# A change to a kernel

A Trainium2 kernel in raw Bass. Each change is traced through the code before it is run; then its result is given, and at the end why.

## The inputs

From the reference program:

~~~python
kernel_name = 'mk_seq_postln_d1_jaxref_r4_98ecc4'
~~~

The reference program's inputs, by name, type and shape:

~~~text
L0_attn_hidden: float32 [8, 512, 512]
L0_attn_time_decay: float32 [512]
L0_attn_time_first: float32 [512]
L0_attn_time_mix_key: float32 [1, 1, 512]
L0_attn_time_mix_value: float32 [1, 1, 512]
L0_attn_time_mix_receptance: float32 [1, 1, 512]
L0_attn_Wk: float32 [512, 512]
L0_attn_Wv: float32 [512, 512]
L0_attn_Wr: float32 [512, 512]
L0_attn_Wo: float32 [512, 512]
L0_ffn_router_w: float32 [8, 512]
L0_ffn_down_w: float32 [8, 16, 512]
L0_ffn_up_w: float32 [8, 512, 16]
~~~

## The kernel

This version passes the check below. Parts that the changes do not touch are left out, as marked.

~~~python
# ... lines 1 to 3 stand in the diff
F32 = mybir.dt.float32
F32R = mybir.dt.float32r
ALU = mybir.AluOpType
ACT = mybir.ActivationFunctionType
AX = mybir.AxisListType
NB, T, H = 8, 512, 512
C = H // 128
NT = T // 128
E, I = 8, 16
EI = E * I
HD = EI + E
U = NB * C
NEG = -1e38
# ... lines 17 to 22 stand in the diff
        def sb(name, shape, dt=F32):
            return ctx.enter_context(nc.sbuf_tensor(name, shape, dt))
        def bank(name, n=1):
            return ctx.enter_context(nc.psum_tensor(name, [128, 512 * n], F32))
        def sem(name):
            return ctx.enter_context(nc.semaphore(name))
        WKH, WKL = sb("WKH", [128, C, H], F32R), sb("WKL", [128, C, H], F32R)
        WVH, WVL = sb("WVH", [128, C, H], F32R), sb("WVL", [128, C, H], F32R)
        WRH, WRL = sb("WRH", [128, C, H], F32R), sb("WRL", [128, C, H], F32R)
        WO = sb("WO", [128, C, H])
        DR = sb("DR", [128, C, HD])
        UP = sb("UP", [128, H])
# ... lines 35 to 41 stand in the diff
        KT = [sb(f"KT{i}", [128, T]) for i in range(NKT)]
        KH, KL = sb("KH", [128, C, T], F32R), sb("KL", [128, C, T], F32R)
# ... lines 44 to 53 stand in the diff
        AGT = sb("AGT", [128, T])
        GS = sb("GS", [128, 3, NT * E])
        GM = sb("GM", [128, 3, NT])
        ST, MV = sb("ST", [128, NT, 6]), sb("MV", [128, NT, 2])
# ... lines 58 to 74 stand in the diff
        spare = EX[1][:, :, :].rearrange("p a t -> p (a t)")
        def step_of(t):
# ... lines 77 to 80 left out
        class Part:
            def __init__(self, k):
# ... lines 83 to 89 stand in the diff
                self.s1, self.s2 = (x[:, i, EI * lo:EI * hi] for i in range(2))
                self.gt, self.eq = (x[:, 2, o + E * E * lo:o + E * E * hi] for o in (0, 256))
# ... lines 92 to 106 stand in the diff
            n = t % NT
            o = HD * (n % 2) + (0 if t // NT == LAST else 512 * (n // 2))
            return PARTS[step_of(t)].hidden_at[:, o:o + HD]
        def up_at(t):
            b, n = divmod(t, NT)
            if b == LAST:
                return (PX[0][:, :], PX[1][:, :], PY[:, 0:512], PY[:, 512:1024])[n]
            return PX[(n + 1) % 2][:, :]
# ... lines 115 to 122 stand in the diff
        SLOTS = range(U)
        def unit(u):
            return 0 <= u < U
        def batch(b):
            return 0 <= b < NB
        @block.sync
        def _(eng):
            def load_xt(b, c):
                if b:
                    eng.wait_ge(q["kt"], 3 * C * (b - 1) + 2 * C + c + 1)
                eng.dma_start(XT[:, c, 1:T + 1], xt[b, 128 * c:128 * c + 128, :]).then_inc(q[f"xt{c}"], 16)
# ... lines 134 to 138 left out
            def store(b, n):
                eng.wait_ge(q["nrm2"], NT * b + n + 1)
                eng.dma_start(out[b, 128 * n:128 * n + 128, :], XN[b % 2][:, n, :]).then_inc(q[f"out{n}"], 16)
            def load_w(dst, src, s):
                eng.dma_start(dst[:, :, :], src.rearrange("(c p) n -> p c n", p=128)).then_inc(q[s], 16)
            eng.dma_start(VEC[:, :, :], vec).then_inc(q["vec"], 16)
# ... lines 145 to 155 left out
            for i in range(2):
                eng.wait_ge(q["lw"], i + 2)
# ... lines 158 to 172 left out
        def _(eng):
            def whole(dst, stage, u, which):
                o = slice(128 * u, 128 * u + 128)
                eng.wait_ge(q[f"ws{which}"], 16)
                for c in range(C):
# ... lines 178 to 215 stand in the diff
                if n == 0:
# ... lines 217 to 225 stand in the diff
                for c in range(C):
                    last = eng.matmul(projected_at(t), RW[(C * b + c) % NRW][:, 128 * n:128 * n + 128], WO[:, c, :],
                                      start=(c == 0), stop=(c == C - 1))
                last.then_inc(q["wo_"], 1)
            def turn(t):
                b, n = divmod(t, NT)
                if t == 0:
                    eng.wait_ge(q["idn"], 1)
# ... lines 234 to 241 left out
                for c in range(C):
                    last = eng.transpose(x_turned_at(t)[:, 128 * c:128 * c + 128],
                                         XN[b % 2][:, n, 128 * c:128 * c + 128], IDN[:, :])
                last.then_inc(q["tr"], 1)
            def hidden(t):
# ... lines 247 to 254 left out
                for c in range(C):
                    last = eng.matmul(hidden_at(t), turned_x(b)[:, c, 128 * n:128 * n + 128], DR[:, c, :],
                                      start=(c == 0), stop=(c == C - 1))
                last.then_inc(q["h"], 1)
            def ffn_turn(k):
                p = PARTS[k]
                eng.wait_ge(q["agd"], k + 1)
                if p.b == LAST:
                    eng.wait_ge(q["res"], NT * LAST + 3 + k - LAST)
                for n in range(p.n):
                    o = slice(128 * n, 128 * n + 128)
                    last = eng.transpose(p.turned_at[:, o], p.s2[:, o], IDN[:, :])
                last.then_inc(q["agt"], 1)
# ... lines 268 to 281 left out
            eng.wait_ge(q["z0"], 1)
            for _ in range(5):
                eng.matmul(PY[:, 0:512], RW[0][:, 0:128], RW[0][:, :], start=True, stop=True)
            for s in SLOTS:
# ... lines 286 to 293 stand in the diff
                            turn(t2 + n + 2)
                        hidden(t2 + n)
                if j == 3 and one:
# ... lines 297 to 304 stand in the diff
                if j == 1 and two:
                    turn(t2)
# ... lines 307 to 316 stand in the diff
                    ffn_up(t2)
                    ffn_up(t2 + 1)
            t5, t6, t7 = (NT * (LAST - i) for i in (2, 1, 0))
# ... lines 320 to 328 left out
        def _(eng):
            eng.preload_act_table_set(TABLES)
# ... lines 331 to 383 stand in the diff
            def normalise(b, n):
                eng.wait_ge(q["nm"], 2 * b + n // 2 + 1)
                act("nrm", XN[b % 2][:, n, :], XN[b % 2][:, n, :], ACT.Identity,
                    bias=NM1[:, n:n + 1], scale=RS1[:, n:n + 1])
            def squares(b, i):
                eng.wait_ge(q["mu2"], 2 * b + i + 1)
                eng.wait_ge(q["agt"], min(b + 1, LAST))
                eng.wait_ge(q["lv2"], b)
                if b == LAST:
                    eng.wait_ge(q["sq2"], NT * b)
                for n in (2 * i, 2 * i + 1):
                    act("sq2", X1T[:, n, :], XN[b % 2][:, n, :], ACT.Square, bias=MU2[:, n:n + 1],
                        accum_out=SQ[:, n:n + 1])
            def rstd2(k):
# ... lines 398 to 404 stand in the diff
            def turned(t):
                b, n = divmod(t, NT)
                eng.wait_ge(q["tr"], t + 1)
                if n == 0:
                    if b == LAST:
                        eng.wait_ge(q["lo"], 3 * C * NB)
                    else:
                        eng.wait_ge(q["agt"], b)
                act("x1t", turned_x(b)[:, :, 128 * n:128 * n + 128],
                    x_turned_at(t).rearrange("p (c t) -> p c t", c=C), ACT.Copy)
            def ffn_copy(k):
# ... lines 416 to 419 left out
                a = p.n // 2
                act("hc", p.hs.rearrange("p (a n) h -> p a (n h)", a=a),
# ... lines 422 to 440 stand in the diff
                eng.wait_ge(q["up_"], NT * min(k, LAST))
                act("agc", p.agt, p.turned_at, ACT.Copy)
            eng.wait_ge(q["vec"], 16)
            act("etd", NTD, VEC[:, 0, :], ACT.Exp)
            for i, (stage, high) in enumerate(((X1T, WKH), (XN[0], WVH), (XN[1], WRH))):
# ... lines 446 to 449 left out
                act("hw", high[:, :, :], stage[:, :, :], ACT.Copy)
                highs(0, i)
# ... lines 452 to 494 stand in the diff
                    ffn_mid(b - 2)
# ... lines 496 to 503 stand in the diff
                          (turned, t7), (turned, t7 + 1), (ffn_mid, LAST - 1), (ffn_out, LAST - 1), (ffn_copy, LAST),
                          (rstd, LAST, 1), (normalise, LAST, 2), (ffn_in, LAST), (turned, t7 + 2), (turned, t7 + 3),
# ... lines 506 to 511 left out
        def _(eng):
            def scan_max(u):
# ... lines 514 to 572 stand in the diff
                    i = C * (2 * b + which) + c
                    if i >= 2 * C + NKT:
                        eng.wait_ge(q["lo"], C * (3 * ((i - NKT) // (2 * C))) + (i - NKT) % (2 * C) + 1)
                eng.scalar_tensor_tensor(out=full(b, which, c), in0=D[:, c, :], scalar=VEC[:, 2 + which, c:c + 1],
                                         in1=XT[:, c, 0:T], op0=ALU.mult, op1=ALU.add).then_inc(q["kt"], 1)
# ... lines 578 to 580 left out
            def residual(t):
# ... lines 582 to 585 left out
                eng.tensor_tensor(xn, xn, projected_at(t), ALU.add).then_inc(q["res"], 1)
            def stats(t):
                b, n = divmod(t, NT)
                eng.wait_ge(q["res"], t + 1)
                eng.bn_stats(ST[:, n, :], XN[b % 2][:, n, :]).then_inc(q["st"], 1)
            def moments(t):
                b, n = divmod(t, NT)
                eng.wait_ge(q["st"], t + 1)
                eng.wait_ge(q["lv"], 2 * b)
                eng.bn_aggr(MV[:, n, :], ST[:, n, :]).then_inc(q["ag"], 1)
            def offsets(b, i):
# ... lines 597 to 600 left out
                eng.scalar_tensor_tensor(out=NM1[:, o], in0=MV[:, o, 0], scalar=-1.0, in1=RS1[:, o],
                                         op0=ALU.mult, op1=ALU.mult).then_inc(q["nm"], 1)
            def residual2(t):
# ... lines 604 to 610 left out
            def mean2(b, i):
# ... lines 612 to 615 left out
            def offsets2(k):
# ... lines 617 to 624 left out
            def gate_max(k):
# ... lines 626 to 628 left out
            def gate_less(k):
# ... lines 630 to 633 left out
            def gate_top(k):
# ... lines 635 to 637 left out
                gt, eq = (g.rearrange("p (n e f) -> p n e f", n=p.n, e=E) for g in (p.gt, p.eq))
                tri = TRI[:, :].rearrange("p (e f) -> p e f", e=E).unsqueeze(1).to_broadcast([128, p.n, E, E])
                def total():
                    eng.wait_ge(q["gx"], k + 1)
                    eng.tensor_reduce(p.gm[1], p.tiled(p.gs[0]), AX.X, ALU.add).then_inc(q["gs"], 1)
                def inverse():
                    eng.wait_ge(q["gs"], k + 1)
                    eng.reciprocal(p.gm[2], p.gm[1]).then_inc(q["gr"], 1)
                def weights():
# ... lines 647 to 649 left out
                def equal():
                    eng.wait_ge(q["gw"], k + 1)
                    eng.tensor_tensor(eq, pick(2), pick(3), ALU.is_equal).then_inc(q["ge"], 1)
                def greater():
                    eng.tensor_tensor(gt, pick(2), pick(3), ALU.is_gt).then_inc(q["gt"], 1)
                def earlier():
# ... lines 656 to 658 left out
                    eng.tensor_tensor(eq, eq, tri, ALU.mult).then_inc(q["gq"], 1)
                def ahead():
                    eng.wait_ge(q["gq"], k + 1)
                    eng.wait_ge(q["gt"], k + 1)
                    eng.tensor_tensor(p.gt, p.gt, p.eq, ALU.add).then_inc(q["ga"], 1)
                def rank():
                    eng.wait_ge(q["ga"], k + 1)
                    eng.tensor_reduce(p.tiled(p.gs[2]), gt, AX.X, ALU.add).then_inc(q["gk"], 1)
                def top():
                    eng.wait_ge(q["gk"], k + 1)
# ... lines 669 to 683 stand in the diff
                eng.wait_ge(q["gg"], k + 1)
                a, o = (s.rearrange("p (n i) -> p n i", i=I) for s in (p.s1, p.s2))
                eng.tensor_tensor(o, a, p.gs[2].unsqueeze(2).to_broadcast([128, p.n * E, I]), ALU.mult)\
                   .then_inc(q["agd"], 1)
            def slot(s):
# ... lines 689 to 744 stand in the diff
            scan_max(0)
            lead(0)
            mixes(0, 2)
            def low_weights(i):
                stage, high, low = stages[i]
                eng.wait_ge(q["hw"], i + 1)
                eng.tensor_tensor(low[:, :, :], stage[:, :, :], high[:, :, :].bitcast(F32), ALU.subtract)\
                   .then_inc(q["lw"], 1)
# ... lines 753 to 758 left out
                    f(*a)
            t5, t6, t7 = (NT * (LAST - i) for i in (2, 1, 0))
# ... lines 761 to 780 stand in the diff
                f(*a)
        @block.gpsimd
        def _(eng):
            def difference(b, c):
                if b == 0 and c == 0:
                    eng.wait_ge(q["cm"], 1)
                eng.wait_ge(q[f"xt{c}"], 16 * (b + 1))
                if b == 1:
                    eng.wait_ge(q["r"], 2)
                if b:
                    eng.wait_ge(q["lo"], 3 * C * (b - 1) + 2 * C + c + 1)
                eng.tensor_tensor(D[:, c, :], XT[:, c, 1:T + 1], XT[:, c, 0:T], ALU.subtract).then_inc(q["d"], 1)
            def lows(b, which, chunks=range(C)):
                hi, lo = ((KH, KL), (VH, VL), (RH, RL))[which]
                for c in chunks:
                    i = C * (3 * b + which) + c
                    eng.wait_ge(q["hi"], i + 1)
# ... lines 798 to 813 stand in the diff
                eng.tensor_scalar(xn, xn, RS1[:, n:n + 1], NM1[:, n:n + 1], ALU.mult, ALU.add)\
                   .then_inc(q["nrp"], 1)
            def normalise2(k):
# ... lines 817 to 822 left out
            eng.memset(XT[:, :, 0:1], 0.0).then_inc(q["cm"], 1)
            eng.memset(IDN[:, :], 0.0).then_inc(q["cm"], 1)
            eng.wait_ge(q["cm"], 2)
            eng.affine_select(out=IDN[:, :], in_=IDN[:, :], compare_op=ALU.not_equal, fill=1.0, base=0,
                              pattern=[[-1, 128]], channel_multiplier=1).then_inc(q["idn"], 1)
            for c in range(C):
                difference(0, c)
            lows(0, 0)
            lows(0, 1)
# ... lines 832 to 840 stand in the diff
                if j == 1 and batch(b - 3):
# ... lines 842 to 850 stand in the diff
                if j in (1, 2) and batch(b + 1):
                    difference(b + 1, 2 * j - 2)
# ... lines 853 to 859 stand in the diff
def kernel(L0_attn_hidden, L0_attn_time_decay, L0_attn_time_first, L0_attn_time_mix_key,
           L0_attn_time_mix_value, L0_attn_time_mix_receptance, L0_attn_Wk, L0_attn_Wv, L0_attn_Wr,
# ... lines 862 to 889 left out
~~~

## The check

Each version is built for the chip and then run in the instruction-level simulator with its race detector on. The run must end, and the outputs must be finite and agree with the reference within bounds. A version can fail by a data race, a semaphore race, a deadlock, NaN or inf, wrong values, a read of memory that it has not written, or a refusal by the build. The simulator fills memory that was never written with NaN and refuses most reads of bytes that still belong to an earlier tile.

## Change 1, to the kernel above

~~~diff
--- before.py
+++ after.py
@@ -1,3 +1,4 @@
+import math
 from contextlib import ExitStack
 import concourse.bass as bass
 from concourse import mybir
@@ -17,6 +18,11 @@
 EPS = 1e-5
 NKT = 3
 NRW = 7
+LEAD = 24.0
+TAIL = 60.0
+MID = 20.0
+E_TAIL = math.exp(-TAIL)
+E_BACK = math.exp(MID - TAIL)
 TABLES = "natural_log_exp_and_others"
 def rwkv_moe_postln(nc, x, xt, vec, wk, wv, wr, wo, dr, up, tri, out):
     with ExitStack() as ctx:
@@ -35,7 +41,7 @@
         IDN = sb("IDN", [128, 128])
         TRI = sb("TRI", [128, E * E])
         VEC = sb("VEC", [128, 5, C])
-        CST = sb("CST", [128, 6, C])
+        CST = sb("CST", [128, 4, C])
         XT = sb("XT", [128, C, T + 1])
         XN = [sb(f"XN{i}", [128, NT, H]) for i in range(2)]
         D = sb("D", [128, C, T])
@@ -44,10 +50,10 @@
         VH, VL = sb("VH", [128, C, T], F32R), sb("VL", [128, C, T], F32R)
         RH, RL = sb("RH", [128, C, T], F32R), sb("RL", [128, C, T], F32R)
         M = sb("M", [128, T + 1])
-        EX = [sb(f"EX{i}", [128, 4, T]) for i in range(2)]
+        EX = [sb(f"EX{i}", [128, 2, T]) for i in range(2)]
         NUM, DEN = sb("NUM", [128, T + 1]), sb("DEN", [128, T + 1])
-        TT = [sb(f"TT{i}", [128, T]) for i in range(2)]
-        NN = [sb(f"NN{i}", [128, T]) for i in range(2)]
+        NU, DQ = sb("NU", [128, T]), sb("DQ", [128, T])
+        SCR = sb("SCR", [128, C, T])
         RW = [sb(f"RW{i}", [128, T]) for i in range(NRW)]
         X1T = sb("X1T", [128, C, T])
         HS = sb("HS", [128, NT, HD])
@@ -58,17 +64,16 @@
         SUM, SQ, MU2 = sb("SUM", [128, NT]), sb("SQ", [128, NT]), sb("MU2", [128, NT])
         LV1, RS1, NM1 = sb("LV1", [128, NT]), sb("RS1", [128, NT]), sb("NM1", [128, NT])
         LV2, RS2, NM2 = sb("LV2", [128, NT]), sb("RS2", [128, NT]), sb("NM2", [128, NT])
-        PK, PR = bank("PK"), bank("PR")
-        PV = [bank("PV0"), bank("PV1")]
+        PK = [bank("PK0"), bank("PK1")]
+        PV, PR = bank("PV"), bank("PR")
         PY = bank("PY", 2)
         PX = [bank("PX0"), bank("PX1")]
-        TD, TF, NTD, CC, NCC = (CST[:, i, :] for i in range(5))
-        ONE, EPC = CST[:, 5, 0:1], CST[:, 5, 1:2]
+        TD, NTD, CC, QB = (CST[:, i, :] for i in range(4))
         def full(b, which, c):
             if which == 2:
                 return D[:, c, :]
             if b == 0:
-                return (TT + NN)[c][:, :] if which else EX[1][:, c, :]
+                return RW[1 + c][:, :] if which else SCR[:, c, :]
             return KT[(C * (2 * b + which) + c) % NKT][:, :]
         LAST = NB - 1
         STEPS = [(b, 0, NT) for b in range(LAST)] + [(LAST, 0, NT // 2), (LAST, NT // 2, NT)]
@@ -83,7 +88,7 @@
                 self.b, lo, hi = STEPS[k]
                 self.tiles, self.n = range(lo, hi), hi - lo
                 tail = self.b == LAST
-                x = EX[0] if tail else X1T
+                x = SCR if tail else X1T
                 hs = spare[:, 0:NT * HD].rearrange("p (n h) -> p n h", n=NT) if tail else HS
                 gs = spare[:, 640:736].rearrange("p (i e) -> p i e", i=3) if tail else GS
                 gm = spare[:, 768:780].rearrange("p (i n) -> p i n", i=3) if tail else GM
@@ -92,15 +97,15 @@
                 self.hs = hs[:, lo:hi, :]
                 self.gs = [gs[:, i, E * lo:E * hi] for i in range(3)]
                 self.gm = [gm[:, i, lo:hi] for i in range(3)]
-                self.agt = (TT[0] if tail else AGT)[:, 128 * lo:128 * hi]
-                self.hidden_at = (PK, PR)[lo // 2] if tail else PY
-                self.turned_at = (PV[lo // 2] if tail else PX[0])[:, 0:128 * (hi - lo)]
+                self.agt = (DQ if tail else AGT)[:, 128 * lo:128 * hi]
+                self.hidden_at = (PK[0], PR)[lo // 2] if tail else PY
+                self.turned_at = ((PV, PK[1])[lo // 2] if tail else PX[0])[:, 0:128 * (hi - lo)]
             def tiled(self, a):
                 return a.rearrange("p (n h) -> p n h", n=self.n)
         PARTS = [Part(k) for k in range(len(STEPS))]
         def projected_at(t):
             b, n = divmod(t, NT)
-            return (PK, PR, PV[0], PV[1])[n][:, :] if b == LAST else PY[:, 512 * (t % 2):512 * (t % 2) + 512]
+            return (PK[0], PR, PV, PK[1])[n][:, :] if b == LAST else PY[:, 512 * (t % 2):512 * (t % 2) + 512]
         def x_turned_at(t):
             return PY[:, 512 * (t % 2):512 * (t % 2) + 512] if t // NT == LAST else PX[t % 2][:, :]
         def hidden_at(t):
@@ -115,8 +120,8 @@
         def sems(names):
             return {n: sem("s_" + n) for n in names.split()}
         q = sems("vec ws0 ws1 ws2 wo dr up tri out0 out1 out2 out3 xt0 xt1 xt2 xt3 xn0 xn1 xn2 xn3 xm0 xm1 xm2 xm3 "
-                 "cst cm idn etd td cc hw lw z0 z1 "
-                 "d kt hi lo k v r m w rl ex1 ex2 den p dd num a bb c e ab n t g ln q f rw "
+                 "cm idn etd td cc hw lw z0 "
+                 "d kt hi lo k v r kc vc rc m w rl eb ea eq den p num bb c e rr t g ln f rw "
                  "wo_ res st ag lv rs nm nrm nrp tr x1t h hc gx gm gd gr gs gw gt ge gq ga gk gg "
                  "sa se sl sn sq sg sh agd agt agc up_ res2 mu2 sq2 lv2 rs2 nm2 nrm2")
         block = ctx.enter_context(nc.Block())
@@ -178,38 +183,37 @@
                     eng.wait_ge(q["kt"], C * which + c + 1)
                     last = eng.matmul(dst[:, :], stage[:, c, o], full(0, which, c), start=(c == 0), stop=(c == C - 1))
                 return last
-            def split(dst, weights, high, low, u, which):
+            def split(dst, weights, high, low, u, which, freed):
                 b, j = divmod(u, C)
                 o = slice(128 * j, 128 * j + 128)
                 wh, wl = weights
                 first = j == 0 if b else u == 1 + which // 2
                 if first and b == 0:
                     eng.wait_ge(q["hw"], which + 1)
-                if first:
-                    eng.wait_ge(q["hi"], C * (3 * b + which + 1))
-                for c in range(C):
-                    eng.matmul(dst[:, :], wh[:, c, o], high[:, c, :], start=(c == 0), stop=False)
-                if first and b == 0:
                     eng.wait_ge(q["lw"], which + 1)
                 for c in range(C):
+                    if first:
+                        eng.wait_ge(q["hi"], C * (3 * b + which) + c + 1)
+                    eng.matmul(dst[:, :], wh[:, c, o], high[:, c, :], start=(c == 0), stop=False)
                     eng.matmul(dst[:, :], wl[:, c, o], high[:, c, :], start=False, stop=False)
-                if first:
-                    eng.wait_ge(q["lo"], C * (3 * b + which + 1))
-                for c in range(C):
+                    if first:
+                        eng.wait_ge(q["lo"], C * (3 * b + which) + c + 1)
                     last = eng.matmul(dst[:, :], wh[:, c, o], low[:, c, :], start=False, stop=(c == C - 1))
+                    if j == C - 1 and c < C - 1:
+                        last.then_inc(q[freed], 1)
                 return last
             def key(u):
-                eng.wait_ge(q["rl"], 4 * u)
-                last = split(PK, (WKH, WKL), KH, KL, u, 0) if u else whole(PK, X1T, u, 0)
+                if u >= 2:
+                    eng.wait_ge(q["num"], u - 1)
+                last = split(PK[u % 2], (WKH, WKL), KH, KL, u, 0, "kc") if u else whole(PK[0], X1T, u, 0)
                 last.then_inc(q["k"], 1)
             def value(u):
-                if u >= 2:
-                    eng.wait_ge(q["c"], u - 1)
-                last = split(PV[u % 2], (WVH, WVL), VH, VL, u, 1) if u else whole(PV[0], XN[0], u, 1)
+                eng.wait_ge(q["c"], u)
+                last = split(PV, (WVH, WVL), VH, VL, u, 1, "vc") if u else whole(PV, XN[0], u, 1)
                 last.then_inc(q["v"], 1)
             def rec(u):
-                eng.wait_ge(q["n"], u)
-                last = split(PR, (WRH, WRL), RH, RL, u, 2) if u > 1 else whole(PR, XN[1], u, 2)
+                eng.wait_ge(q["rw"], u)
+                last = split(PR, (WRH, WRL), RH, RL, u, 2, "rc") if u > 1 else whole(PR, XN[1], u, 2)
                 last.then_inc(q["r"], 1)
             def project(t):
                 b, n = divmod(t, NT)
@@ -217,9 +221,7 @@
                     eng.wait_ge(q["rw"], C * (b + 1))
                     if b == 0:
                         eng.wait_ge(q["wo"], 16)
-                if b == LAST:
-                    eng.wait_ge(q["c"], U)
-                elif n == 0:
+                if n == 0 and b < LAST:
                     eng.wait_ge(q["hc"], b)
                 elif n >= 2:
                     eng.wait_ge(q["res"], t - 1)
@@ -286,8 +288,7 @@
                 b, j = divmod(s, C)
                 t1, t2, t3 = (NT * (b - i) for i in (1, 2, 3))
                 one, two, three = (batch(b - i) for i in (1, 2, 3))
-                if unit(s):
-                    key(s)
+                key(s)
                 if j == 2 and two:
                     for n in range(NT):
                         if n < 2:
@@ -297,8 +298,9 @@
                     project(t1 + 1)
                 if j == 1 and two:
                     project(t2 + 3)
-                if unit(s):
-                    value(s)
+                if j == 0 and two:
+                    project(t2 + 2)
+                value(s)
                 if j == 0 and three:
                     ffn_up(t3 + 2)
                     ffn_up(t3 + 3)
@@ -307,10 +309,7 @@
                     turn(t2 + 1)
                 if j == 3 and two:
                     ffn_turn(b - 2)
-                if j == 0 and two:
-                    project(t2 + 2)
-                if unit(s):
-                    rec(s)
+                rec(s)
                 if j == 2 and one:
                     project(t1)
                 if j == 3 and two:
@@ -331,53 +330,49 @@
             def act(s, *a, **k):
                 eng.activation(*a, **k).then_inc(q[s], 1)
             def decay_gates(u):
-                j, w, ex = u % C, PK[:, :], EX[u % 2]
+                j, w, ex = u % C, PK[u % 2], EX[u % 2]
                 eng.wait_ge(q["w"], u + 1)
                 if u >= 2:
-                    eng.wait_ge(q["a"], u - 1)
-                    eng.wait_ge(q["g"], u - 1)
+                    eng.wait_ge(q["num"], u - 1)
+                    eng.wait_ge(q["bb"], u - 1)
+                    eng.wait_ge(q["e"], u - 1)
                 if u == 0:
                     eng.wait_ge(q["cc"], 2)
-                act("rl", ex[:, 0, :], w, ACT.Relu, bias=NCC[:, j:j + 1])
-                act("rl", ex[:, 1, :], w, ACT.Relu, bias=CC[:, j:j + 1], scale=-1.0)
-                act("rl", ex[:, 2, :], w, ACT.Relu)
-                act("rl", ex[:, 3, :], w, ACT.Relu, scale=-1.0)
+                act("rl", ex[:, 0, :], w[:, :], ACT.Relu, scale=-1.0)
+                act("rl", ex[:, 1, :], w[:, :], ACT.Relu, bias=QB[:, j:j + 1], scale=-1.0)
+                act("rl", w[:, :], w[:, :], ACT.Relu)
             def decay_exps(u):
-                ex = EX[u % 2]
-                eng.wait_ge(q["rl"], 4 * u + 2)
-                act("ex1", ex[:, 0:2, :], ex[:, 0:2, :], ACT.Exp, scale=-1.0)
-                eng.wait_ge(q["rl"], 4 * u + 4)
-                act("ex2", ex[:, 2:4, :], ex[:, 2:4, :], ACT.Exp, scale=-1.0)
+                w, ex = PK[u % 2], EX[u % 2]
+                eng.wait_ge(q["rl"], 3 * u + 1)
+                act("eb", ex[:, 0, :], ex[:, 0, :], ACT.Exp, scale=-1.0)
+                eng.wait_ge(q["rl"], 3 * u + 3)
+                act("ea", w[:, :], w[:, :], ACT.Exp, scale=-1.0)
+                act("eq", ex[:, 1, :], ex[:, 1, :], ACT.Exp, bias=LEAD, scale=-1.0)
             def receptance(u):
                 eng.wait_ge(q["r"], u + 1)
-                if u < 2:
-                    eng.wait_ge(q["lo"], 2 * C)
-                if u >= 2:
-                    eng.wait_ge(q["q"], u - 1)
-                act("ab", TT[u % 2][:, :], PR[:, :], ACT.Abs)
-                if u >= 2:
-                    eng.wait_ge(q["rw"], u - 1)
-                act("n", NN[u % 2][:, :], PR[:, :], ACT.Relu, scale=-1.0)
-                eng.wait_ge(q["ab"], u + 1)
-                act("t", TT[u % 2][:, :], TT[u % 2][:, :], ACT.Exp, scale=-1.0)
+                act("rr", PR[:, :], PR[:, :], ACT.Relu, bias=TAIL)
+                eng.wait_ge(q["rr"], u + 1)
+                act("t", PR[:, :], PR[:, :], ACT.Exp, scale=-1.0)
             def log_g(u):
                 eng.wait_ge(q["g"], u + 1)
-                act("ln", TT[u % 2][:, :], TT[u % 2][:, :], ACT.Ln)
+                act("ln", PR[:, :], PR[:, :], ACT.Ln, scale=math.exp(MID))
             def factor(u):
-                eng.wait_ge(q["q"], u + 1)
-                act("f", NN[u % 2][:, :], NN[u % 2][:, :], ACT.Exp, scale=-1.0)
+                eng.wait_ge(q["ln"], u + 1)
+                act("f", PR[:, :], PR[:, :], ACT.Exp, scale=-1.0)
             def highs(b, which, chunks=range(C)):
-                high, free = ((KH, "k"), (VH, "v"), (RH, "r"))[which]
+                high, done, freed = ((KH, "k", "kc"), (VH, "v", "vc"), (RH, "r", "rc"))[which]
                 for c in chunks:
                     i = C * (3 * b + which) + c
                     eng.wait_ge(q["kt"], i + 1)
-                    if c == 0:
-                        eng.wait_ge(q[free], C * b)
+                    if b and c < C - 1:
+                        eng.wait_ge(q[freed], (C - 1) * (b - 1) + c + 1)
+                    elif b:
+                        eng.wait_ge(q[done], C * b)
                     act("hi", high[:, c, :], full(b, which, c), ACT.Copy)
             def rstd(b, i):
                 o = slice(2 * i, 2 * i + 2)
                 eng.wait_ge(q["ag"], NT * b + 2 * i + 2)
-                act("lv", LV1[:, o], MV[:, o, 1], ACT.Ln, bias=EPC)
+                act("lv", LV1[:, o], MV[:, o, 1], ACT.Ln, bias=EPS)
                 eng.wait_ge(q["lv"], 2 * b + i + 1)
                 eng.wait_ge(q["nrp"], NT // 2 * b)
                 act("rs", RS1[:, o], LV1[:, o], ACT.Exp, scale=-0.5)
@@ -398,7 +393,7 @@
                 p = PARTS[k]
                 o = slice(p.tiles[0], p.tiles[-1] + 1)
                 eng.wait_ge(q["sq2"], NT * p.b + p.tiles[-1] + 1)
-                act("lv2", LV2[:, o], SQ[:, o], ACT.Ln, bias=EPC, scale=1.0 / H)
+                act("lv2", LV2[:, o], SQ[:, o], ACT.Ln, bias=EPS, scale=1.0 / H)
                 eng.wait_ge(q["lv2"], k + 1)
                 eng.wait_ge(q["nrm2"], NT * p.b)
                 act("rs2", RS2[:, o], LV2[:, o], ACT.Exp, scale=-0.5)
@@ -422,19 +417,18 @@
                     p.hidden_at[:, 0:512 * a].rearrange("p (a h) -> p a h", a=a)[:, :, 0:2 * HD], ACT.Copy)
             def ffn_in(k):
                 p = PARTS[k]
-                hid = p.hs[:, :, 0:EI]
                 eng.wait_ge(q["hc"], k + 1)
-                act("sa", p.tiled(p.s1), hid, ACT.Abs)
-                act("sn", p.tiled(p.s2), hid, ACT.Relu, scale=-1.0)
+                act("sa", p.tiled(p.s1), p.hs[:, :, 0:EI], ACT.Relu, bias=TAIL)
+                eng.wait_ge(q["gd"], k + 1)
+                act("gx", p.gs[0], p.gs[0], ACT.Exp)
                 eng.wait_ge(q["sa"], k + 1)
                 act("se", p.s1, p.s1, ACT.Exp, scale=-1.0)
-                eng.wait_ge(q["gd"], k + 1)
-                act("gx", p.gs[0], p.gs[0], ACT.Exp)
+            def ffn_mid(k):
+                p = PARTS[k]
                 eng.wait_ge(q["se"], k + 1)
-                act("sl", p.s1, p.s1, ACT.Ln, bias=ONE)
-            def ffn_mid(k):
-                eng.wait_ge(q["sq"], k + 1)
-                act("sg", PARTS[k].s1, PARTS[k].s1, ACT.Exp, scale=-1.0)
+                act("sl", p.s1, p.s1, ACT.Ln, bias=E_BACK, scale=math.exp(MID))
+                eng.wait_ge(q["sl"], k + 1)
+                act("sg", p.s1, p.s1, ACT.Exp, scale=-1.0)
             def ffn_out(k):
                 p = PARTS[k]
                 eng.wait_ge(q["agt"], k + 1)
@@ -452,43 +446,41 @@
             for s in SLOTS:
                 b, j = divmod(s, C)
                 one, two, three = (batch(b - i) for i in (1, 2, 3))
-                if unit(s - 2):
-                    log_g(s - 2)
+                t2 = NT * (b - 2)
+                if unit(s - 1):
+                    log_g(s - 1)
                 if j == 2 and two:
-                    turned(NT * (b - 2) + 2)
-                    turned(NT * (b - 2) + 3)
+                    turned(t2 + 2)
+                    turned(t2 + 3)
                 if j == 1 and three:
                     rstd2(b - 3)
                 if j == 1 and two:
                     rstd(b - 2, 0)
+                    normalise(b - 2, 0)
                 if unit(s - 1):
-                    receptance(s - 1)
-                if j == 1 and two:
-                    normalise(b - 2, 0)
-                if unit(s - 2):
-                    factor(s - 2)
-                if j == 0 and b and batch(b):
+                    factor(s - 1)
+                if j == 0 and b:
                     highs(b, 2)
                 if j == 2 and two:
                     ffn_copy(b - 2)
                 if j == 3 and batch(b + 1):
                     highs(b + 1, 0, range(3))
-                if s and unit(s):
+                if s:
                     decay_gates(s)
+                    decay_exps(s)
+                receptance(s)
                 if j == 2 and two:
                     ffn_in(b - 2)
                 if j == 3 and batch(b + 1):
                     highs(b + 1, 0, range(3, C))
                 if j == 3 and two:
                     ffn_out(b - 2)
-                if s and unit(s):
-                    decay_exps(s)
                 if j == 0 and three:
                     squares(b - 3, 0)
                     squares(b - 3, 1)
                 if j == 1 and two:
-                    turned(NT * (b - 2))
-                    turned(NT * (b - 2) + 1)
+                    turned(t2)
+                    turned(t2 + 1)
                     rstd(b - 2, 1)
                     normalise(b - 2, 2)
                 if j == 2 and two:
@@ -496,8 +488,8 @@
                 if j == 3 and batch(b + 1):
                     highs(b + 1, 1)
             t6, t7 = NT * (LAST - 1), NT * LAST
-            for f, *a in ((log_g, U - 2), (receptance, U - 1), (factor, U - 2), (squares, LAST - 2, 0),
-                          (log_g, U - 1), (rstd, LAST - 1, 0), (factor, U - 1), (squares, LAST - 2, 1),
+            for f, *a in ((log_g, U - 1), (factor, U - 1), (squares, LAST - 2, 0),
+                          (rstd, LAST - 1, 0), (squares, LAST - 2, 1),
                           (rstd2, LAST - 2), (normalise, LAST - 1, 0), (turned, t6), (turned, t6 + 1),
                           (rstd, LAST - 1, 1), (normalise, LAST - 1, 2), (turned, t6 + 2), (turned, t6 + 3),
                           (rstd, LAST, 0), (ffn_copy, LAST - 1), (ffn_in, LAST - 1), (normalise, LAST, 0),
@@ -514,59 +506,53 @@
                 j = u % C
                 eng.wait_ge(q["k"], u + 1)
                 eng.wait_ge(q["w"], u)
-                eng.tensor_tensor_scan(M[:, 1:T + 1], TD[:, j:j + 1].to_broadcast([128, T]), PK[:, :], NEG,
+                eng.tensor_tensor_scan(M[:, 1:T + 1], TD[:, j:j + 1].to_broadcast([128, T]), PK[u % 2][:, :], NEG,
                                        ALU.add, ALU.max).then_inc(q["m"], 1)
             def lead(u):
-                j = u % C
+                j, pk = u % C, PK[u % 2]
                 eng.wait_ge(q["m"], u + 1)
-                eng.scalar_tensor_tensor(out=PK[:, :], in0=PK[:, :], scalar=VEC[:, 1, j:j + 1],
+                eng.scalar_tensor_tensor(out=pk[:, :], in0=pk[:, :], scalar=NTD[:, j:j + 1],
                                          in1=M[:, 0:T], op0=ALU.add, op1=ALU.subtract).then_inc(q["w"], 1)
             def scan_den(u):
-                ex = EX[u % 2]
-                eng.wait_ge(q["ex1"], u + 1)
+                eng.wait_ge(q["eb"], u + 1)
+                eng.wait_ge(q["ea"], u + 1)
                 eng.wait_ge(q["e"], u)
-                eng.tensor_tensor_scan(DEN[:, 1:T + 1], ex[:, 0, :], ex[:, 1, :], 0.0, ALU.mult, ALU.add)\
+                eng.tensor_tensor_scan(DEN[:, 1:T + 1], PK[u % 2][:, :], EX[u % 2][:, 0, :], 0.0, ALU.mult, ALU.add)\
                    .then_inc(q["den"], 1)
             def value_kept(u):
-                ex = EX[u % 2]
+                b = EX[u % 2][:, 0, :]
                 eng.wait_ge(q["v"], u + 1)
                 eng.wait_ge(q["den"], u + 1)
-                eng.tensor_tensor(ex[:, 1, :], ex[:, 1, :], PV[u % 2][:, :], ALU.mult).then_inc(q["p"], 1)
+                eng.tensor_tensor(b, b, PV[:, :], ALU.mult).then_inc(q["p"], 1)
             def value_now(u):
-                pv = PV[u % 2]
-                eng.wait_ge(q["ex2"], u + 1)
-                eng.tensor_tensor(pv[:, :], EX[u % 2][:, 3, :], pv[:, :], ALU.mult).then_inc(q["bb"], 1)
-            def past_den(u):
-                eng.wait_ge(q["den"], u + 1)
-                eng.wait_ge(q["ex2"], u + 1)
-                eng.tensor_tensor(DEN[:, 0:T], EX[u % 2][:, 2, :], DEN[:, 0:T], ALU.mult).then_inc(q["dd"], 1)
+                eng.wait_ge(q["eq"], u + 1)
+                eng.wait_ge(q["p"], u + 1)
+                eng.tensor_tensor(PV[:, :], EX[u % 2][:, 1, :], PV[:, :], ALU.mult).then_inc(q["bb"], 1)
             def scan_num(u):
-                ex = EX[u % 2]
+                eng.wait_ge(q["p"], u + 1)
+                eng.wait_ge(q["c"], u)
+                eng.tensor_tensor_scan(NUM[:, 1:T + 1], PK[u % 2][:, :], EX[u % 2][:, 0, :], 0.0, ALU.mult, ALU.add)\
+                   .then_inc(q["num"], 1)
+            def numerator(u):
+                eng.wait_ge(q["num"], u + 1)
+                eng.wait_ge(q["bb"], u + 1)
                 eng.wait_ge(q["rw"], u)
-                eng.memset(NUM[:, 0:1], 0.0).then_inc(q["z1"], 1)
-                eng.wait_ge(q["p"], u + 1)
-                eng.tensor_tensor_scan(NUM[:, 1:T + 1], ex[:, 0, :], ex[:, 1, :], 0.0, ALU.mult, ALU.add)\
-                   .then_inc(q["num"], 1)
-            def past_num(u):
-                eng.wait_ge(q["num"], u + 1)
-                eng.wait_ge(q["z1"], u + 1)
-                eng.tensor_tensor(NUM[:, 0:T], EX[u % 2][:, 2, :], NUM[:, 0:T], ALU.mult).then_inc(q["a"], 1)
-            def numerator(u):
-                eng.wait_ge(q["a"], u + 1)
-                eng.wait_ge(q["bb"], u + 1)
-                eng.tensor_tensor(NUM[:, 0:T], NUM[:, 0:T], PV[u % 2][:, :], ALU.add).then_inc(q["c"], 1)
+                eng.tensor_tensor(NU[:, :], NUM[:, 0:T], PV[:, :], ALU.add).then_inc(q["c"], 1)
             def gate(u):
                 eng.wait_ge(q["e"], u + 1)
                 eng.wait_ge(q["t"], u + 1)
-                eng.scalar_tensor_tensor(out=TT[u % 2][:, :], in0=TT[u % 2][:, :], scalar=1.0, in1=EX[u % 2][:, 3, :],
+                eng.scalar_tensor_tensor(out=PR[:, :], in0=PR[:, :], scalar=E_TAIL, in1=DQ[:, :],
                                          op0=ALU.add, op1=ALU.mult).then_inc(q["g"], 1)
             def weigh(u):
                 b, j = divmod(u, C)
                 eng.wait_ge(q["f"], u + 1)
                 eng.wait_ge(q["c"], u + 1)
+                if u == 0:
+                    eng.wait_ge(q["lo"], 2 * C)
                 if u >= NRW:
                     eng.wait_ge(q["wo_"], NT * ((u - NRW) // C + 1))
-                eng.tensor_tensor(RW[u % NRW][:, :], NUM[:, 0:T], NN[u % 2][:, :], ALU.mult).then_inc(q["rw"], 1)
+                eng.scalar_tensor_tensor(out=RW[u % NRW][:, :], in0=NU[:, :], scalar=E_BACK, in1=PR[:, :],
+                                         op0=ALU.mult, op1=ALU.mult).then_inc(q["rw"], 1)
             def mix(b, which, c):
                 eng.wait_ge(q["d"], C * b + c + 1)
                 if which < 2:
@@ -669,15 +655,11 @@
                     eng.scalar_tensor_tensor(out=p.gs[2], in0=p.gs[2], scalar=2.0, in1=p.gs[1],
                                              op0=ALU.is_lt, op1=ALU.mult).then_inc(q["gg"], 1)
                 return [(f,) for f in (total, inverse, weights, equal, greater, earlier, ahead, rank, top)]
-            def silu_log(k):
-                p = PARTS[k]
-                eng.wait_ge(q["sl"], k + 1)
-                eng.wait_ge(q["sn"], k + 1)
-                eng.tensor_tensor(p.s1, p.s1, p.s2, ALU.add).then_inc(q["sq"], 1)
             def silu(k):
                 p = PARTS[k]
                 eng.wait_ge(q["sg"], k + 1)
-                eng.tensor_tensor(p.tiled(p.s1), p.tiled(p.s1), p.hs[:, :, 0:EI], ALU.mult).then_inc(q["sh"], 1)
+                eng.scalar_tensor_tensor(out=p.tiled(p.s1), in0=p.tiled(p.s1), scalar=E_BACK, in1=p.hs[:, :, 0:EI],
+                                         op0=ALU.mult, op1=ALU.mult).then_inc(q["sh"], 1)
             def silu_gate(k):
                 p = PARTS[k]
                 eng.wait_ge(q["sh"], k + 1)
@@ -689,56 +671,42 @@
                 b, j = divmod(s, C)
                 t1, t2, t3 = (NT * (b - i) for i in (1, 2, 3))
                 top, two, three = batch(b - 1), batch(b - 2), batch(b - 3)
-                def now(*fs):
-                    return [(f, s) for f in fs if s and unit(s)]
-                def past(*fs):
-                    return [(f, s - 1) for f in fs if unit(s - 1)]
                 def when(ok, *steps):
                     return list(steps) if ok else []
                 def mixed(a, which, *cs):
                     return [(mix, a, which, c) for c in cs if a and batch(a)]
-                weight = [(weigh, s - 2)] if unit(s - 2) else []
+                head = [(scan_max, s), (lead, s)] if s else []
+                weight = [(weigh, s - 1)] if s else []
+                body = [(scan_den, s), (value_kept, s), (scan_num, s), (value_now, s), (numerator, s)]
+                last = [(gate, s)]
                 if j == 0:
-                    return (when(three, (residual2, t3), (residual2, t3 + 1), (mean2, b - 3, 0))
-                            + past(scan_den) + mixed(b, 2, 0) + now(scan_max, lead)
-                            + mixed(b, 2, 1) + past(value_kept) + mixed(b, 2, 2) + past(past_den, value_now)
-                            + mixed(b, 2, 3) + weight + past(scan_num) + when(two, (residual, t2 + 1)) + past(past_num)
-                            + when(three, (residual2, t3 + 2)) + past(numerator)
-                            + when(three, (residual2, t3 + 3)) + past(gate)
-                            + when(three, (mean2, b - 3, 1)))
+                    return (mixed(b, 2, 0, 1) + head + weight + mixed(b, 2, 2, 3)
+                            + when(three, (residual2, t3), (residual2, t3 + 1), (mean2, b - 3, 0)) + body
+                            + when(two, (residual, t2 + 1)) + last
+                            + when(three, (residual2, t3 + 2), (residual2, t3 + 3), (mean2, b - 3, 1)))
                 if j == 1:
-                    return (when(two, (stats, t2), (stats, t2 + 1), (moments, t2), (moments, t2 + 1)) + past(scan_den)
-                            + when(two, (residual, t2 + 2), (offsets, b - 2, 0)) + now(scan_max, lead)
-                            + when(two, (stats, t2 + 2)) + past(value_kept) + when(three, (offsets2, b - 3))
-                            + past(past_den, value_now) + when(two, (residual, t2 + 3)) + weight + past(scan_num)
-                            + when(two, (stats, t2 + 3)) + past(past_num)
-                            + when(two, (moments, t2 + 2), (moments, t2 + 3)) + past(numerator)
-                            + when(two, (offsets, b - 2, 1)) + past(gate))
+                    return (head + weight + when(two, (stats, t2), (stats, t2 + 1), (moments, t2), (moments, t2 + 1),
+                                                 (residual, t2 + 2), (offsets, b - 2, 0)) + body
+                            + when(two, (stats, t2 + 2)) + when(three, (offsets2, b - 3))
+                            + when(two, (residual, t2 + 3), (stats, t2 + 3), (moments, t2 + 2), (moments, t2 + 3)) + last
+                            + when(two, (offsets, b - 2, 1)))
                 if j == 2:
                     gates = gate_top(b - 2) if two else []
-                    big = past(scan_num, past_num, numerator, gate) + mixed(b + 1, 0, 0, 1, 2)
-                    body = []
-                    for n in range(max(len(gates), len(big))):
-                        body += big[n:n + 1] + gates[n:n + 1]
-                    return (past(scan_den, value_kept) + now(scan_max, lead) + past(past_den, value_now) + weight
-                            + when(two, (gate_max, b - 2), (gate_less, b - 2)) + body
-                            + when(two, (silu_log, b - 2), (silu, b - 2), (silu_gate, b - 2)))
-                return (past(scan_den) + now(scan_max, lead) + past(value_kept) + when(top, (residual, t1))
-                        + past(past_den) + mixed(b + 1, 0, 3) + past(value_now) + mixed(b + 1, 1, 0) + weight
-                        + past(scan_num) + mixed(b + 1, 1, 1) + past(past_num) + mixed(b + 1, 1, 2) + past(numerator)
-                        + mixed(b + 1, 1, 3) + past(gate))
+                    return (head + weight + mixed(b + 1, 0, 0, 1, 2) + when(two, (gate_max, b - 2), (gate_less, b - 2))
+                            + body + gates + last + when(two, (silu, b - 2), (silu_gate, b - 2)))
+                return (head + weight + when(top, (residual, t1)) + mixed(b + 1, 0, 3) + mixed(b + 1, 1, 0, 1) + body
+                        + mixed(b + 1, 1, 2) + last + mixed(b + 1, 1, 3))
             eng.memset(RW[0][:, :], 0.0).then_inc(q["z0"], 1)
             eng.memset(M[:, 0:1], NEG).then_inc(q["z0"], 1)
             eng.memset(DEN[:, 0:1], 0.0).then_inc(q["z0"], 1)
-            eng.memset(ONE, 1.0).then_inc(q["z0"], 1)
-            eng.memset(EPC, EPS).then_inc(q["z0"], 1)
-            eng.wait_ge(q["z0"], 5)
+            eng.memset(NUM[:, 0:1], 0.0).then_inc(q["z0"], 1)
+            eng.wait_ge(q["z0"], 4)
             eng.wait_ge(q["etd"], 1)
             eng.tensor_scalar(TD, NTD, -1.0, None, ALU.mult).then_inc(q["td"], 1)
             eng.wait_ge(q["td"], 1)
             eng.tensor_tensor(CC, TD, VEC[:, 1, :], ALU.add).then_inc(q["cc"], 1)
             eng.wait_ge(q["cc"], 1)
-            eng.tensor_scalar(NCC, CC, -1.0, None, ALU.mult).then_inc(q["cc"], 1)
+            eng.tensor_scalar(QB, CC, -1.0, LEAD, ALU.mult, ALU.add).then_inc(q["cc"], 1)
             stages = ((X1T, WKH, WKL), (XN[0], WVH, WVL), (XN[1], WRH, WRL))
             mixes(0, 0)
             mixes(0, 1)
@@ -761,20 +729,19 @@
             def gating(k):
                 return [(gate_max, k), (gate_less, k)] + gate_top(k)
             g6, g7, g8 = gating(LAST - 1), gating(LAST), gating(LAST + 1)
-            for f, *a in ([(scan_den, U - 1), (value_kept, U - 1), (past_den, U - 1), (value_now, U - 1), (weigh, U - 2),
-                           (scan_num, U - 1), (residual2, t5), (residual, t6 + 1), (past_num, U - 1),
-                           (residual2, t5 + 1), (mean2, LAST - 2, 0), (numerator, U - 1), (gate, U - 1),
+            for f, *a in ([(residual2, t5), (weigh, U - 1), (residual, t6 + 1),
+                           (residual2, t5 + 1), (mean2, LAST - 2, 0),
                            (stats, t6), (stats, t6 + 1), (moments, t6), (moments, t6 + 1), (residual2, t5 + 2),
                            (residual2, t5 + 3), (mean2, LAST - 2, 1), (residual, t6 + 2), (offsets, LAST - 1, 0),
-                           (stats, t6 + 2), (weigh, U - 1), (offsets2, LAST - 2), (residual, t6 + 3),
+                           (stats, t6 + 2), (offsets2, LAST - 2), (residual, t6 + 3),
                            (stats, t6 + 3), (moments, t6 + 2), (moments, t6 + 3), (offsets, LAST - 1, 1),
                            (residual, t7), (stats, t7), (residual, t7 + 1), (stats, t7 + 1), (moments, t7),
-                           (moments, t7 + 1)] + [(offsets, LAST, 0)] + g6[:6] + [(silu_log, LAST - 1)] + g6[6:]
+                           (moments, t7 + 1)] + [(offsets, LAST, 0)] + g6
                           + [(residual, t7 + 2), (silu, LAST - 1), (silu_gate, LAST - 1), (stats, t7 + 2),
                              (residual, t7 + 3), (stats, t7 + 3), (moments, t7 + 2), (moments, t7 + 3), (offsets, LAST, 1)] + g7[:2]
                           + [(residual2, t6), (residual2, t6 + 1), (mean2, LAST - 1, 0)] + g7[2:6]
-                          + [(silu_log, LAST)] + g7[6:] + [(silu, LAST), (silu_gate, LAST)] + g8[:2]
-                          + [(residual2, t6 + 2), (residual2, t6 + 3), (mean2, LAST - 1, 1)] + g8[2:6] + [(silu_log, LAST + 1)] + g8[6:]
+                          + g7[6:] + [(silu, LAST), (silu_gate, LAST)] + g8[:2]
+                          + [(residual2, t6 + 2), (residual2, t6 + 3), (mean2, LAST - 1, 1)] + g8[2:]
                           + [(silu, LAST + 1), (silu_gate, LAST + 1), (offsets2, LAST - 1), (residual2, t7),
                              (residual2, t7 + 1), (mean2, LAST, 0), (residual2, t7 + 2), (residual2, t7 + 3),
                              (mean2, LAST, 1), (offsets2, LAST), (offsets2, LAST + 1)]):
@@ -798,16 +765,10 @@
                     eng.tensor_tensor(lo[:, c, :], full(b, which, c), hi[:, c, :].bitcast(F32), ALU.subtract)\
                        .then_inc(q["lo"], 1)
             def denominator(u):
-                eng.wait_ge(q["dd"], u + 1)
-                eng.wait_ge(q["ex2"], u + 1)
-                eng.wait_ge(q["bb"], u + 1)
-                e2 = EX[u % 2][:, 3, :]
-                eng.tensor_tensor(e2, DEN[:, 0:T], e2, ALU.add).then_inc(q["e"], 1)
-            def exponent(u):
-                eng.wait_ge(q["ln"], u + 1)
-                eng.wait_ge(q["n"], u + 1)
-                eng.tensor_tensor(NN[u % 2][:, :], TT[u % 2][:, :], NN[u % 2][:, :], ALU.add)\
-                   .then_inc(q["q"], 1)
+                eng.wait_ge(q["den"], u + 1)
+                eng.wait_ge(q["eq"], u + 1)
+                eng.wait_ge(q["g"], u)
+                eng.tensor_tensor(DQ[:, :], DEN[:, 0:T], EX[u % 2][:, 1, :], ALU.add).then_inc(q["e"], 1)
             def normalise(b, n):
                 xn = XN[b % 2][:, n, :]
                 eng.wait_ge(q["nm"], 2 * b + n // 2 + 1)
@@ -832,9 +793,7 @@
             lows(0, 2, range(1))
             for s in SLOTS:
                 b, j = divmod(s, C)
-                if unit(s - 2):
-                    exponent(s - 2)
-                if j == 0 and b and batch(b):
+                if j == 0 and b:
                     lows(b, 2)
                 if j == 1 and batch(b - 2):
                     normalise(b - 2, 1)
@@ -842,9 +801,8 @@
                     normalise2(b - 3)
                 if j == 3 and batch(b + 1):
                     lows(b + 1, 0)
-                if unit(s - 1):
-                    denominator(s - 1)
-                if s == 1:
+                denominator(s)
+                if s == 0:
                     lows(0, 2, range(1, C))
                 if j == 1 and batch(b - 2):
                     normalise(b - 2, 3)
@@ -853,7 +811,7 @@
                     difference(b + 1, 2 * j - 1)
                 if j == 3 and batch(b + 1):
                     lows(b + 1, 1)
-            for f, *a in ((exponent, U - 2), (denominator, U - 1), (exponent, U - 1), (normalise2, LAST - 2),
+            for f, *a in ((normalise2, LAST - 2),
                           (normalise, LAST - 1, 1), (normalise, LAST - 1, 3), (normalise, LAST, 1),
                           (normalise, LAST, 3), (normalise2, LAST - 1), (normalise2, LAST), (normalise2, LAST + 1)):
                 f(*a)
~~~

### Trace

1. The diff, in its order.
- Constants: `LEAD`, `TAIL`, `MID`, `E_TAIL`, `E_BACK` are added, with `math`.
- SBUF: `CST` goes from 6 rows to 4 and `EX` from 4 rows to 2. `TT`/`NN` go out. `NU`, `DQ` and `SCR` come in.
- PSUM: `PK` becomes two banks and `PV` one.
- `full(0, ...)` now lies in `RW[1..4]` and `SCR`. The tail parts use `SCR`, `DQ`, `PK[0]`, `PR`, `PV`, `PK[1]`.
- Semaphores: `eb ea eq kc vc rc rr` come in; `ex1 ex2 dd a ab n q z1 cst` go out.
- TensorE: `split` interleaves its waits per chunk and frees chunks. The waits of `key`, `value`, `rec` and `project` change, and `project(t2 + 2)` moves.
- ScalarE: the gates, exps, receptance, log, factor, highs, biases and FFN change. The slot order changes, with `log_g(s - 1)` and `factor(s - 1)` in slot s.
- VectorE: the body of unit s moves into slot s and `weigh` is now `s - 1`. `slot` and the tail are rewritten.
- GpSimd: `exponent` goes out and `denominator(s)` runs in slot s.

2. PSUM space: PK 2, PV 1, PR 1, PY 2, PX 2 make 8 banks, which is the whole of PSUM. SBUF per partition: `EX` loses 2 x 2 x 2 KiB = 8 KiB, and four `TT`/`NN` tiles lose 8 KiB. `NU`, `DQ` add 4 KiB and `SCR` adds 8 KiB. The sum shrinks, so space closes.

3. Is `spare` still large enough with `EX[1]` at 2 x 512 = 1024 elements? It is read up to NT * HD = 544, 640:736 and 768:780. All fit. `SCR` has four rows and `x[:, 2, ...]` is legal.

4. Operands: `scan_den` reads PK (PSUM) and EX. `numerator` reads NUM and PV, `gate` reads PR and DQ, `weigh` reads NU and PR. Each has one PSUM input, which is the limit in the Trainium skill's PSUM page. GpSimd touches DEN, EX and DQ only, all SBUF. The activations take float biases such as `bias=TAIL`. The Trainium skill's ScalarE page allows scale and bias as immediates; how the builder lowers them is not printed.

5. Arithmetic: `lead` gives w = k + NTD - Mprev, so a = exp(-relu(w)) and b = exp(-relu(-w)). QB = LEAD - CC, so `eq` is exp(min(LEAD, w + CC)). At the first element w is about 1e38, a = 0 and q = e^24, both finite. `gate` holds e^-60 (1 + e^-r) DQ, and `ln` with scale e^20 adds 20. `f` then carries e^40, and `E_BACK` = e^-40 cancels it. The values close.

6. Bank reuse: `key(u)` waits `q["num"] >= u - 1`, so `scan_num(u - 2)` has left PK[u % 2]. `value(u)` waits `c >= u` and `rec(u)` waits `rw >= u`, covering the last readers of PV and PR. `decay_gates(u)` waits `num`, `bb` and `e` for u - 2, covering all readers of EX. `denominator(u)` waits `g >= u` for DQ.

7. Chunk reuse: `kc` rises three times per batch, at j = 3. `highs(b, 0)` with c = 0 waits 3(b - 1) + 1, which for b = 1 is 1, the first release by unit 3. Chunk 3 waits `k >= 4b`. `lows` follows `hi`. This closes.

8. First-batch aliases: RW[1..4] hold `full(0, 1, c)`. `weigh(0)` waits `lo >= 8`, and `value(0)` was waited on through `v`. NUM[:, 0:1] and DEN[:, 0:1] are set before `z0` reaches 4. No unwritten byte is found here.

9. Slot 0 on VectorE: `scan_den(0)`, `value_kept(0)`, `scan_num(0)`, `value_now(0)`, `numerator(0)`, `gate(0)`. `gate(0)` needs `t`, from `receptance(0)` in ScalarE's slot 0, and `e`, from `denominator(0)` in GpSimd's slot 0. Slot 1: VectorE runs `scan_max(1)`, `lead(1)`, `weigh(0)`. ScalarE runs `log_g(0)`, `factor(0)`, then `decay_gates(1)`. No cycle for b = 0 or 1, since `two` is false there.

10. Slot 8 (b = 2, j = 0): VectorE runs `mixed(2, 2, 0, 1)`, head, `weigh(7)` and the later mixes. ScalarE runs `log_g(7)`, `factor(7)` (f = 8), then `highs(2, 2)`. `factor(7)` stands before the wait on the late mixes, so this slot closes. `gate(8)` ends VectorE's part, apart from steps for `three`.

11. Slot 9 (b = 2, j = 1, `two` true, t2 = 0) is where normalisation first enters. Does ScalarE's order agree with VectorE's? ScalarE issues:
- `log_g(8)`, waiting `g >= 9`, met by `gate(8)`;
- `rstd(b - 2, 0)` = `rstd(0, 0)`, waiting `q["ag"] >= NT * b + 2 * i + 2` = 2;
- `normalise(0, 0)`;
- only then `factor(s - 1)` = `factor(8)`, which raises `f` to 9.

12. VectorE in slot 9 returns `head + weight + when(two, (stats, t2), (stats, t2 + 1), (moments, t2), (moments, t2 + 1), ...)`. `weight` is `[(weigh, s - 1)]` = `weigh(8)`, whose first wait is `eng.wait_ge(q["f"], u + 1)`, so f >= 9. `moments(0)` and `moments(1)`, the only instructions that raise `ag` to 2, come after it in the same stream.

13. Can either wait be met from elsewhere? `f` is raised only by `factor`, once per unit, and stands at 8 after slot 8. `ag` is raised only by `moments`. Batch 0's moments appear only in the j == 1 branch with `two`, so `ag` is 0. Each engine's stream blocks at its wait: ScalarE at `ag >= 2` before `factor(8)`, VectorE at `f >= 9` before `moments(0)`. The cycle is closed and needs no timing.

14. Why the earlier version avoided this: slot 9 of VectorE put `stats` and `moments` at the head, and `weigh(s - 2)` after `value_now`. The change moved `weight` in front of the moments while `factor` stayed behind `rstd`.

15. Remaining places. `project` for the last batch now also waits `res >= t - 1` for n >= 2. The TensorE tail order is left out, so nothing is decided there. The third `rl` writes PK in place after two ScalarE reads; the engine is strict FIFO by the Trainium skill's TensorE page, and the old `value_now` overwrote PV after `value_kept` with no `p` wait either. Whether that alone suffices need not be settled.

16. Ranking: the cycle at slot 9 between `weigh(8)` and `rstd(0, 0)` is certain on every schedule. It comes before any output or tail code is reached. The float biases and the tail wait are only possible faults. The forecast is a deadlock.

Verdict before the run: it deadlocks (chance of passing: 3 in 100).

### Result

The version deadlocked.

~~~text
DeadlockException: Deadlock detected!
simulate(): machine quiescent with 43 timeline(s) still parked — deadlock:
  core 0 I-2422: parked on SemWait { wait: SyncWait { sync_type: semaphore, id: 156, ant_name: Some("s_g"), wait_mode: sem_ge_imm, wait_value: Some(3), wait_reg: None }, receive_overhead_ns: 8 }
  core 0 I-3820: parked on SemWait { wait: SyncWait { sync_type: semaphore, id: 132, ant_name: Some("s_d"), wait_mode: sem_ge_imm, wait_value: Some(7), wait_reg: None }, receive_overhead_ns: 7 }
  core 0 I-403: parked on SemWait { wait: SyncWait { sync_type: semaphore, id: 152, ant_name: Some("s_c"), wait_mode: sem_ge_imm, wait_value: Some(3), wait_reg: None }, receive_overhead_ns: 29 }
[cut]
~~~

## Trying a fix

The wait `s_d` >= 7 is `mix(1, 0, 2)`: C*1 + 2 + 1 = 7. In slot 2 VectorE issues it before its body. GpSimd issues `difference(1, 2)`, the seventh, only after `denominator(2)`, whose `den` >= 3 needs `scan_den(2)` in that body. The new lines `denominator(s)` and `mixed(b + 1, 0, 0, 1, 2)` before `body` close this cycle. `s_g` >= 3 (`log_g(2)`) and `s_c` >= 3 (`value(3)`) follow from it. A repair must run `scan_den` first; moving the mixes behind `body` leaves GpSimd's order alone. The cycle of steps 11 to 13 comes later: `factor` ahead of `rstd` opens it. The added `res` wait in `project` also reaches the last batch's separate banks, where it protects nothing and would likely block if those projections precede `turn(t6)`.

~~~diff
--- before.py
+++ after.py
@@ -224,5 +224,5 @@
                 if n == 0 and b < LAST:
                     eng.wait_ge(q["hc"], b)
-                elif n >= 2:
+                elif n >= 2 and b < LAST:
                     eng.wait_ge(q["res"], t - 1)
                 for c in range(C):
@@ -450,4 +450,5 @@
                 if unit(s - 1):
                     log_g(s - 1)
+                    factor(s - 1)
                 if j == 2 and two:
                     turned(t2 + 2)
@@ -458,6 +459,4 @@
                     rstd(b - 2, 0)
                     normalise(b - 2, 0)
-                if unit(s - 1):
-                    factor(s - 1)
                 if j == 0 and b:
                     highs(b, 2)
@@ -693,6 +692,7 @@
                 if j == 2:
                     gates = gate_top(b - 2) if two else []
-                    return (head + weight + mixed(b + 1, 0, 0, 1, 2) + when(two, (gate_max, b - 2), (gate_less, b - 2))
-                            + body + gates + last + when(two, (silu, b - 2), (silu_gate, b - 2)))
+                    return (head + weight + when(two, (gate_max, b - 2), (gate_less, b - 2))
+                            + body + mixed(b + 1, 0, 0, 1, 2) + gates + last
+                            + when(two, (silu, b - 2), (silu_gate, b - 2)))
                 return (head + weight + when(top, (residual, t1)) + mixed(b + 1, 0, 3) + mixed(b + 1, 1, 0, 1) + body
                         + mixed(b + 1, 1, 2) + last + mixed(b + 1, 1, 3))
~~~

In slot 2 `scan_den(2)` now frees `denominator(2)`, then the differences and mixes follow. In slot 9 `factor(8)` frees `weigh(8)` before the moments are needed. The last batch's projections stay guarded by `rw` >= 32, which covers the last readers of all four banks. No count or space total changes. The printed slots close when followed through batch 3; the remaining risk is in the left-out tail orders and in a race or a numerical fault that the deadlock hid. Chance of passing: 73 in 100.

The patched version deadlocked.

~~~text
DeadlockException: Deadlock detected!
simulate(): machine quiescent with 10 timeline(s) still parked — deadlock:
  Core 0: DVE waits for PE, PE waits for DVE.
  Core 0: DVE is stuck at I-4041 (TensorScalarPtr, kernel.py:553): s_wo_ (Sem160) is 3 and must be >= 4. PE I-704 (Matmult, kernel.py:229) would add 1, but comes 28 instructions after I-667, where PE is stuck; 28 more instructions would add to it.
  Core 0: PE is stuck at I-667 (EventSemaphore, just before kernel.py:197): s_rw (Sem159) is 7 and must be >= 8. DVE I-4041 (TensorScalarPtr, kernel.py:553) would add 1, but DVE is stuck at it; 24 more instructions would add to it.
[cut]
~~~

### A second try, on top of the first

The first fault is gone: the run now passes slot 2 and reaches slot 8, where another one shows. VectorE is stuck in `weigh(7)`. With `NRW` = 7 that unit reuses `RW[0]` and waits `wo_` >= 4, but `project(3)` is issued in slot 9. TensorE is stuck in `rec(8)`, which waits `rw` >= 8, before it gets there. Change 1 moved `weigh(7)` from slot 9 to slot 8 and kept the ring. `project(3)` cannot move up, as it needs `residual(1)`, behind the body of slot 8. A repair must supply one more buffer. With eight, `weigh(7)` needs no wait, and `weigh(8)` waits for `project(3)`, issued before `rec(9)`. The same slip would stop `weigh(31)`: seven buffers ask for `wo_` >= 28, eight for 24.

~~~diff
--- before.py
+++ after.py
@@ -18,5 +18,5 @@
 EPS = 1e-5
 NKT = 3
-NRW = 7
+NRW = 8
 LEAD = 24.0
 TAIL = 60.0
~~~

In slot 9 `project(3)` waits only for `res` >= 2, met in slot 8, so `weigh(8)` can proceed; each later batch repeats this pattern. The extra tile costs 2 KiB per partition, while change 1 saved about 4, and the printed tiles sum to about 202 KiB of 208. Projections index the ring by `NRW` too, so eight is consistent. What remains is the left-out tail order and any race or value fault not yet reached. Chance of passing: 77 in 100.

The patched version passed the check.

The run confirms that with the eighth buffer and the edits of the first try no deadlock remains in the simulator; the patched version was not run on a chip. The patch cures the faults. It gives up issuing three mixes ahead of the body in slot 2 of each batch, and 2 KiB per partition. The first forecast's "The printed slots close when followed through batch 3" is false: slot 8 did not. Its "A repair must run `scan_den` first" is too strict: issuing the differences ahead of `denominator(s)` on GpSimd would also open the cycle of slot 2, since their printed waits are met by then. The second try's "`project(3)` cannot move up" and "must supply one more buffer" are too strict as well: with `residual(1)` ahead of `weigh(7)` and `project(3)` ahead of `rec(8)`, the printed waits of slot 8 would close with seven buffers, and the order of the tail around `weigh(31)` would have to change too. This order was not run, and the lines of `residual` that are left out may add waits. The `res` edit guessed at left-out lines, and no run tested it alone.

## Why change 1 failed

Each engine's stream stops at an unmet wait. In the code only GpSimd raises `d` and only VectorE raises `den`, so neither wait could be met from elsewhere. Before the change, slot 2 of VectorE ran `past_den(1)` and `value_now(1)` ahead of the mixes, and GpSimd handled `denominator(1)` before the differences, so its waits were already met.

The second rule is that of a ring: a buffer may be rewritten only after its last reader, and that reader must be reachable before the writer's stream needs it. `weigh(7)` used to stand in slot 9 behind `residual(3)`, which itself waits for `project(3)`, so seven buffers were enough. One slot earlier they are one too few.

A chip with these waits would hang too; not run.

The trace in hindsight. The outcome was reached by a wrong cause: the run stopped in slot 2, before slot 9.

Step 4's "GpSimd touches DEN, EX and DQ only" holds for `denominator` alone: `lows` also reads `SCR` and `RW` through `full`, still all SBUF, so nothing turned on it. Step 9 is false in "No cycle for b = 0 or 1, since `two` is false there": slot 2 has b = 0, and `mix(1, 0, 2)` needs d = 7 while d stands at 6. Step 10 is false in "so this slot closes": `weigh(7)` waits `wo_` >= 4 there, as the first try's run shows. Step 13's "stands at 8 after slot 8" is the right count in program order, but the failing version never gets there: `f` stops at 2, after `factor(1)`. Step 16 wrongly calls the slot 9 cycle "certain on every schedule": no schedule of the failing version reaches it.

Steps 11 to 13 do describe a further cycle in the failing code, masked by the two before it and not seen in any run. The patched version lacks it: `factor(s - 1)` directly follows `log_g(s - 1)`, ahead of `rstd(b - 2, 0)`.

The message comes from `simulate()`, so the build did not refuse the float biases, and the patched version passes with them. The patched version drops step 15's tail wait for the last batch, so its pass does not show whether that wait would have blocked.

To carry over. When a unit's work moves to an earlier slot, walk every j of the first batches on all engines, including prefetch for batch b + 1 and the reuse of each ring. Here, check that no GpSimd wait ahead of `difference` depends on VectorE work queued behind the mixes that need it, and recount `NRW` against the slot of the `project` that frees a buffer.
